# A change to a kernel

A Trainium2 kernel in raw Bass. Each change is traced through the code before it is run; then its result is given, and at the end why.

## The inputs

From the reference program:

~~~python
kernel_name = 'mk_vit_tower_cls_d1_tok_img2048_r4_5ffa75'
~~~

The reference program's inputs, by name, type and shape:

~~~text
x: float32 [8, 256, 64, 2]
cls_tok: float32 [1, 1, 512]
L0_tok_log_dt: float32 [256]
L0_tok_B_ri: float32 [256, 64, 2]
L0_tok_inv_A_real: float32 [256, 64]
L0_tok_A_imag: float32 [256, 64]
L0_attn_c_attn_w: float32 [576, 512]
L0_attn_c_attn_b: float32 [576]
L0_attn_c_proj_w: float32 [512, 512]
L0_attn_c_proj_b: float32 [512]
L0_ffn_router_w: float32 [32, 512]
L0_ffn_expert_bias: float32 [32]
L0_ffn_gate_w: float32 [32, 256, 512]
L0_ffn_up_w: float32 [32, 256, 512]
L0_ffn_down_w: float32 [32, 512, 256]
L0_ffn_shared_gate_w: float32 [256, 512]
L0_ffn_shared_up_w: float32 [256, 512]
L0_ffn_shared_down_w: float32 [512, 256]
~~~

## The kernel

This version passes the check below. Parts that the changes do not touch are left out, as marked.

~~~python
from contextlib import ExitStack
import numpy as np
import concourse.bass as bass
from concourse import mybir
NCH = 8
SEQ = 512
DM = 512
HD = 32
EPS = 1e-5
NEXP = 32
FF = 256
ALPHA = 7.0
NT = 17
TOKENS = 128 * (NT - 1) + NCH
SLOTS = TOKENS * 4 // 128 + NEXP
NS = SLOTS + 5
# ... lines 17 to 26 left out
    done(V.scalar_tensor_tensor(out=t, in0=k, scalar=-LN2_HI, in1=t, op0=ALU.mult, op1=ALU.add))
    done(V.scalar_tensor_tensor(out=t, in0=k, scalar=-LN2_LO, in1=t, op0=ALU.mult, op1=ALU.add))
# ... lines 29 to 35 left out
        done(V.scalar_tensor_tensor(out=k, in0=k, scalar=1 / fact[n], in1=t, op0=ALU.add, op1=ALU.mult))
    done(V.scalar_tensor_tensor(out=out, in0=k, scalar=1.0, in1=scale.bitcast(mybir.dt.float32), op0=ALU.add, op1=ALU.mult))
def ssm_stage(nc, T, H, preload):
# ... lines 39 to 48 left out
    with ExitStack() as ctx:
        sb = lambda name, shape, dt=f32: ctx.enter_context(nc.sbuf_tensor(name, shape, dt))
        sem = lambda name: ctx.enter_context(nc.semaphore(name))
# ... lines 52 to 124 left out
            def done(ins):
                steps[0] += 1
                ins.then_inc(dve_step, 1)
                dve.wait_ge(dve_step, steps[0])
# ... lines 129 to 214 left out
def attention_inputs(nc, ctx, T, H):
# ... lines 216 to 222 left out
    tiles = {n: ctx.enter_context(nc.sbuf_tensor("at_" + n, s, mybir.dt.float32)) for n, s in shapes.items()}
    loads = [(t[:], T[n].partition_broadcast(128) if n == "bo" else T[n]) for n, t in tiles.items()]
    return tuple(tiles.values()), loads + [(H[:, NT - 1, :], T["cls"].partition_broadcast(128))]
def attention_stage(nc, T, H, inputs):
    f32, bf16, fr = mybir.dt.float32, mybir.dt.bfloat16, mybir.dt.float32r
    ALU, ACT, AX = mybir.AluOpType, mybir.ActivationFunctionType, mybir.AxisListType
    KC = DM // 128
    NB = 4
    STEPS = 2 * NB
    ITERS = NCH // NB
    GROUPS = 4 * STEPS
    NK = 1 + 2 * 128
    CLS = 2 * NCH
    SCALE = float(HD) ** -0.5
# ... lines 237 to 259 left out
    with ExitStack() as ctx:
        sb = lambda name, shape, dt=f32: ctx.enter_context(nc.sbuf_tensor("at_" + name, shape, dt))
        pb = lambda name, shape, dt=f32: ctx.enter_context(nc.psum_tensor("at_" + name, shape, dt))
        sem = lambda name: ctx.enter_context(nc.semaphore("at_" + name))
        watt, wo, bias, bo, ident, maskf, selh, selv, quad = inputs
# ... lines 265 to 268 left out
        mv = sb("mv", [128, 2, 2])
        ve = sb("ve", [128, 2])
        rstd = sb("rstd", [128, 2])
# ... lines 272 to 280 left out
        xT = sb("xT", [128, KC, 128])
# ... lines 282 to 300 left out
        xn_ready = sem("xn_ready")
# ... lines 302 to 317 left out
        with nc.Block() as block:
            @block.tensor
            def _(pe):
# ... lines 321 to 337 left out
                with pe.Fori(0, ITERS) as it:
                    def project_in(b):
                        for p in range(2):
                            bank, uses = transposed(it, ("x", b, p))
                            pe.wait_ge(xn_ready, it * (2 * NB) + 2 * b + p + 2)
                            pe.wait_ge(tp_free[bank], uses)
# ... lines 344 to 346 left out
                            last.then_inc(tp_full[bank], 1)
                        for p in range(2):
                            bank, uses = transposed(it, ("x", b, p))
                            pe.wait_ge(tp_free[bank], uses + 1)
# ... lines 351 to 360 left out
                        bank, uses = transposed(it, ("v", b, 0))
                        pe.wait_ge(qk_free, it * QK_USES + QK[("qkv", b, 5)] + 3)
                        pe.wait_ge(tp_free[bank], uses)
# ... lines 364 to 366 left out
                        last.then_inc(tp_full[bank], 1)
                    def scores(n, j):
                        b, p, g = n // 2, n % 2, 4 * n + j
                        for m in range(4):
                            pe.wait_ge(exp_done, it * (4 * GROUPS) + 4 * g + m + 1)
# ... lines 372 to 382 left out
                            nc.tensor.matmul(S[m][:, keys - 128:keys], identb[:], maskb[:], start=False, stop=True,
                                             skip_group_check=True).then_inc(sc_full, 1)
                    def transpose_probs(g):
                        n, j = divmod(g, 4)
                        pe.wait_ge(exp_done, it * (4 * GROUPS) + 4 * g + 8)
                        for kc in range(1 + n % 2):
                            bank, uses = transposed(it, ("p", g, kc))
                            pe.wait_ge(tp_free[bank], uses)
# ... lines 391 to 393 left out
                            last.then_inc(tp_full[bank], 1)
                        pe.wait_ge(tp_full[bank], uses)
                        pe.sem_inc(pg_read, 1)
                    def context(n):
                        b, p = n // 2, n % 2
                        bank, uses = transposed(it, ("r", n, 0))
                        pe.wait_ge(rec_ready, it * STEPS + n + 1)
                        pe.wait_ge(p0_done, it * GROUPS + 4 * n + 6)
                        pe.wait_ge(tp_free[bank], uses)
                        pe.sem_inc(turn, 1)
                        nc.tensor.transpose(tp[bank][:, 0:128], r2[:, n % 2, :], ident[:]).then_inc(tp_full[bank], 1)
# ... lines 405 to 414 left out
                        pe.wait_ge(tp_free[bank], uses + 1)
# ... lines 416 to 449 left out
            def _(act):
                A = nc.scalar
                A.copy(wh[:], watt[:]).then_inc(wh_ready, 1)
                A.copy(oh[:], wo[:]).then_inc(wh_ready, 1)
                act.wait_ge(cls_step, 1)
                A.copy(xT[:], tp[0][:].rearrange("p (k t) -> p k t", k=KC)).then_inc(act_step, 1)
# ... lines 456 to 463 left out
                A.activation(kT[:, 1, 0:1], qk[:, 0:1], ACT.Identity, bias=bias[:, 4:5]).then_inc(act_step, 1)
                A.activation(v0[:], qk[:, 128:256], ACT.Identity, bias=bias[:, 5:6]).then_inc(act_step, 1)
# ... lines 466 to 468 left out
                with act.Fori(0, ITERS) as it:
                    def evacuate(use, dst, view):
                        bank, uses = transposed(it, use)
                        if bank == 0:
                            act.wait_ge(tp_full[0], uses)
                            A.copy(dst, view(tp[0])).then_inc(tp_free[0], 1)
                    def project_in(b):
                        for p in range(2):
                            bank, uses = transposed(it, ("x", b, p))
                            act.wait_ge(tp_full[bank], uses)
                            A.copy(xh[:, :, 128 * p:128 * p + 128],
                                   tp[bank][:].rearrange("p (k t) -> p k t", k=KC)).then_inc(xh_ready, 1)
                        for m in range(6):
# ... lines 482 to 489 left out
                            if m < 4:
                                A.activation(qT[:, b % 2, m, :], src, ACT.Identity, bias=bias[:, m:m + 1],
                                             scale=SCALE).then_inc(qk_free, 1)
                            else:
                                dst = kT[:, b % 2, 1:NK] if m == 4 else vT[:]
                                A.activation(dst, src, ACT.Identity, bias=bias[:, m:m + 1]).then_inc(qk_free, 1)
                        evacuate(("v", b, 0), vtok[:, b % 2], lambda t: t[:, 0:256].rearrange("p (k d) -> p k d", k=2)[:, :, 0:HD])
                    def probs(n, j):
                        g = 4 * n + j
                        act.wait_ge(pg_read, it * GROUPS + g + 1)
                        act.wait_ge(p0_done, it * GROUPS + g + 1)
                        for m in range(4):
                            keys = 129 if n % 2 == 0 else NK
                            act.wait_ge(max_done, it * (4 * GROUPS) + 4 * g + m + 1)
# ... lines 504 to 513 left out
                    def context(n):
# ... lines 515 to 517 left out
                        A.copy(rb[:], qk[:]).then_inc(qk_free, 1)
                    def split_context(n):
                        act.wait_ge(ctx_ready, it * STEPS + n + 2)
                        A.copy(ch[:], ctxT[:]).then_inc(ch_ready, 1)
# ... lines 522 to 536 left out
            def _(dve):
# ... lines 538 to 544 left out
                def moments(tiles, count):
# ... lines 546 to 549 left out
                    for q in range(len(tiles)):
                        V.bn_aggr(mv[:, q, :], st6[:, q, :]).then_inc(aggr, 1)
                    dve.wait_ge(aggr, count)
                    dve.sem_inc(dve_turn, 1)
                    V.tensor_scalar(ve[:, 0:len(tiles)], mv[:, 0:len(tiles), 1], 1.0, EPS, ALU.mult, ALU.add).then_inc(var_ready, 1)
                def normalize(q, h):
                    V.tensor_scalar(xn[:, q, :], h, mv[:, q, 0:1], rstd[:, q:q + 1], ALU.subtract, ALU.mult).then_inc(xn_ready, 1)
# ... lines 557 to 560 left out
                V.tensor_tensor(wl[:], watt[:], wh[:].bitcast(f32), ALU.subtract).then_inc(wl_ready, 1)
# ... lines 562 to 565 left out
                V.tensor_tensor(H[:, CLS, :], H[:, CLS, :], bo[:], ALU.add).then_inc(dve_step, 1)
                dve.wait_ge(dve_step, 3)
                V.tensor_tensor(H[:, CLS, :], H[:, CLS, :], qk[:], ALU.add).then_inc(dve_step, 1)
# ... lines 569 to 572 left out
                with dve.Fori(0, ITERS) as it:
                    def evacuate(use, dst, view):
                        bank, uses = transposed(it, use)
# ... lines 576 to 580 left out
                    def batch_moments(b):
                        k = it * (2 * NB) + 2 * b
                        dve.wait_ge(xn_ready, k + 1)
                        dve.sem_inc(dve_turn, 1)
                        moments([tile(b, 0), tile(b, 1)], k + 3)
                    def rows(b):
                        k = it * (2 * NB) + 2 * b
                        dve.wait_ge(rstd_ready, it * NB + b + 2)
                        for p in range(2):
                            if b == 0:
                                dve.wait_ge(cls_step, 1)
                            else:
                                bank, uses = transposed(it, ("x", b - 1, p))
                                dve.wait_ge(tp_full[bank], uses)
                            dve.sem_inc(dve_turn, 1)
                            normalize(p, tile(b, p))
                    def first_column(g):
# ... lines 598 to 600 left out
                        dve.wait_ge(exp_done, it * (4 * GROUPS) + 4 * g + 8)
# ... lines 602 to 604 left out
                    def project_in(b):
                        for p in range(2):
                            bank, uses = transposed(it, ("x", b, p))
                            dve.wait_ge(xh_ready, it * (2 * NB) + 2 * b + p + 1)
                            part = xh[:, :, 128 * p:128 * p + 128]
                            V.tensor_tensor(xl[:, :, 128 * p:128 * p + 128],
                                            tp[bank][:].rearrange("p (k t) -> p k t", k=KC), part.bitcast(f32),
                                            ALU.subtract).then_inc(tp_free[bank], 1)
                        evacuate(("v", b, 0), vtok[:, b % 2], lambda t: t[:, 0:256].rearrange("p (k d) -> p k d", k=2)[:, :, 0:HD])
                    def maxima(n, j):
                        g = 4 * n + j
                        for m in range(4):
                            keys = 129 if n % 2 == 0 else NK
                            dve.wait_ge(sc_full, it * (4 * GROUPS) + 4 * g + m + 1)
                            dve.wait_ge(exp_done, it * (4 * GROUPS) + 4 * g + m + 1)
# ... lines 620 to 627 left out
                    def reciprocals(n):
                        dve.wait_ge(exp_done, it * (4 * GROUPS) + 16 * n + 16 + 4)
# ... lines 630 to 635 left out
                    def split_context(n):
                        dve.wait_ge(ch_ready, it * STEPS + n + 1)
                        dve.sem_inc(dve_turn, 1)
                        V.tensor_tensor(cl[:], ctxT[:], ch[:].bitcast(f32), ALU.subtract).then_inc(ctx_split, 1)
# ... lines 640 to 674 left out
            def _(pool):
                P = nc.gpsimd
# ... lines 677 to 680 left out
                P.tensor_scalar(bias[:, 0:4], bias[:, 0:4], SCALE, None, ALU.mult).then_inc(pool_step, 2)
# ... lines 682 to 684 left out
                P.tensor_tensor(ol[:], wo[:], oh[:].bitcast(f32), ALU.subtract).then_inc(wl_ready, 1)
# ... lines 686 to 689 left out
                with pool.Fori(0, ITERS) as it:
                    def rows(b):
                        for p in range(2):
                            k = it * (2 * NB) + 2 * b + p
                            pool.wait_ge(xn_ready, k + 2)
                            pool.sem_inc(pool_turn, 1)
                            h = H[:, bass.ds(k, 1), :].rearrange("q o d -> q (o d)")
                            P.tensor_tensor(h, h, bo[:], ALU.add).then_inc(hb_ready, 1)
                    def split_keys(b):
                        pool.wait_ge(qk_free, it * QK_USES + QK[("qkv", b, 5)] + 3)
                        pool.sem_inc(pool_turn, 1)
                        P.tensor_copy(qh[:, b % 2], qT[:, b % 2, :, 128:256]).then_inc(high_ready, 1)
                        P.tensor_copy(kp[:, 0], kT[:, b % 2]).then_inc(high_ready, 1)
                        pool.wait_ge(high_ready, it * (3 * NB) + 3 * b + 2)
                        pool.sem_inc(pool_turn, 1)
                        P.tensor_tensor(ql[:, b % 2], qT[:, b % 2, :, 128:256], qh[:, b % 2].bitcast(f32), ALU.subtract)
                        P.tensor_tensor(kp[:, 1], kT[:, b % 2], kp[:, 0].bitcast(f32), ALU.subtract).then_inc(high_ready, 1)
                        pool.wait_ge(high_ready, it * (3 * NB) + 3 * b + 3)
                        pool.sem_inc(pool_turn, 1)
                        for part, k_ in enumerate((kh, kl)):
                            P.tensor_tensor(k_[:, b % 2], kp[:, part].bitcast(f32).unsqueeze(1).to_broadcast([128, 4, NK + 1]),
                                            quad[:].unsqueeze(2).to_broadcast([128, 4, NK + 1]), ALU.mult).then_inc(keys_ready, 1)
# ... lines 712 to 715 left out
                        split_keys(b)
def route_stage(nc, T, H, slot_info, slot_rows):
    f32, bf16, i32, u32 = mybir.dt.float32, mybir.dt.bfloat16, mybir.dt.int32, mybir.dt.uint32
    ALU, ACT, AX = mybir.AluOpType, mybir.ActivationFunctionType, mybir.AxisListType
    KC = DM // 128
# ... lines 721 to 728 stand in the diff
        sb = lambda name, shape, dt=f32: ctx.enter_context(nc.sbuf_tensor("rt_" + name, shape, dt))
        sem = lambda name: ctx.enter_context(nc.semaphore("rt_" + name))
        ident = sb("ident", [128, 128])
        upf = sb("upf", [128, 128])
        upper = sb("upper", [128, 128], bf16)
        onesb = sb("onesb", [128, 128], bf16)
        iota = sb("iota", [128, 128])
        rowid = sb("rowid", [128, 1])
        isrow = sb("isrow", [128, 1])
        rw = sb("rw", [128, KC, NE])
        eb = sb("eb", [128, NE])
        sgu = sb("sgu", [128, KC, 2 * FF])
        sdn = sb("sdn", [128, FC, DM])
        mhalf = sb("mhalf", [128, 1])
        zero = sb("zero", [128, DM + NE])
        st6 = sb("st6", [128, NT, 6])
        mv = sb("mv", [128, NT, 2])
        ve = sb("ve", [128, NT])
        rstd = sb("rstd", [128, NT])
# ... lines 748 to 754 stand in the diff
        top = sb("top", [128, NT, 8])
        topi = sb("topi", [128, NT, 8], u32)
        topf = sb("topf", [128, NT, 8])
        pick = sb("pick", [128, NT, 4, NE], bf16)
        mask = sb("mask", [128, NT, NE], bf16)
        tsum = sb("tsum", [128, NT, 1])
        cnt = sb("cnt", [128, 6, NE])
        cnti = sb("cnti", [128, NE], i32)
# ... lines 763 to 782 stand in the diff
        tab, rowp = bank[6], bank[7]
        in_ready, w_ready, zero_done, x2_done, acc_done = (sem(n) for n in ("in_ready", "w_ready", "zero_done", "x2_done", "acc_done"))
# ... lines 785 to 791 stand in the diff
        gu_full, gu_taken, gate_ready, silu_ready, act_ready = (sem(n) for n in ("gu_full", "gu_taken", "gate_ready", "silu_ready", "act_ready"))
        y_full, y_taken, down_done = sem("y_full"), sem("y_taken"), sem("down_done")
        info_ready, row_full, rank_read = sem("info_ready"), sem("row_full"), sem("rank_read")
        with nc.Block() as block:
            @block.sync
            def _(sp):
                for dst, name in ((ident[:], "ident"), (upf[:], "upper"), (iota[:], "iota"), (rowid[:], "rowid"), (isrow[:], "isrow")):
                    sp.dma_start(dst, T[name]).then_inc(in_ready, 16)
                sp.dma_start(rw[:], T["router"]).then_inc(in_ready, 16)
# ... lines 801 to 805 left out
                sp.dma_start(T["acc"][TOKENS:TOKENS + 128, :], zero[:, 0:DM]).then_inc(zero_done, 16)
                sp.wait_ge(probs_ready, 1)
                for t in range(NT):
                    n = 128 if t < CLS else TOKENS - 128 * CLS
                    sp.dma_start(T["x2"][128 * t:128 * t + n, :], xa[0:n, t, :]).then_inc(x2_done, 16)
                for t in range(NT):
                    n = 128 if t < CLS else TOKENS - 128 * CLS
                    sp.wait_ge(y_taken, t + 1)
                    sp.dma_start(T["acc"][128 * t:128 * t + n, :], H[0:n, t, :]).then_inc(acc_done, 16)
                sp.wait_ge(zero_done, 32)
                sp.wait_ge(x2_done, 16 * NT)
                sp.wait_ge(acc_done, 16 * NT)
            @block.tensor
            def _(pe):
                M = nc.tensor.matmul
# ... lines 821 to 827 stand in the diff
                            last = nc.tensor.transpose(tx[t % 2][:, 128 * kc:128 * kc + 128],
                                                       xa[:, t, 128 * kc:128 * kc + 128], ident[:])
# ... lines 830 to 858 stand in the diff
                    n = 128 * len(tiles)
                    if q:
                        pe.wait_ge(gu_taken, q)
                    for m in range(2 * FC):
                        for kc in range(KC):
                            last = M(gu[m][:, 0:n], sgu[:, kc, 128 * m:128 * m + 128],
                                     xT[:, kc, 128 * tiles[0]:128 * tiles[0] + n], start=(kc == 0), stop=(kc == KC - 1))
                    last.then_inc(gu_full, 1)
                def down(q):
                    pe.wait_ge(act_ready, q + 1)
                    for k, t in enumerate(GROUPS[q]):
                        if t >= 2:
                            pe.wait_ge(y_taken, t - 1)
                        for c in range(FC):
                            last = M(yb[t % 2][:], actT[q % 2][:, c, 128 * k:128 * k + 128], sdn[:, c, :],
                                     start=(c == 0), stop=(c == FC - 1))
                        last.then_inc(y_full, 1)
                    pe.wait_ge(y_full, GROUPS[q][-1] + 1)
# ... lines 877 to 888 stand in the diff
                gate_up(2)
                pe.wait_ge(mask_ready, 1)
                flat = mask[:].rearrange("p t e -> p (t e)")
                M(rank[0][:], upper[:], flat[:, 0:512], start=True, stop=False, skip_group_check=True)
                for d in range(1, NT - 1):
                    M(rank[0][:, NE * d:512], onesb[:], flat[:, 0:512 - NE * d], start=False, stop=(d == NT - 2),
                      skip_group_check=True)
                M(rank[1][:, 0:NE], upper[:], mask[:, NT - 1, :], start=True, stop=False, skip_group_check=True)
                for t in range(NT - 1):
                    M(rank[1][:, 0:NE], onesb[:], mask[:, t, :], start=False, stop=(t == NT - 2), skip_group_check=True)
                for t in range(NT):
                    last = M(rank[1][:, NE:2 * NE], onesb[:], mask[:, t, :], start=False, stop=(t == NT - 1),
                             skip_group_check=True)
                last.then_inc(rank_full, 1)
# ... lines 903 to 915 stand in the diff
                             skip_group_check=True)
                last.then_inc(row_full, 1)
# ... lines 918 to 946 stand in the diff
                steps = [0]
                def done(ins):
                    steps[0] += 1
                    ins.then_inc(dve_step, 1)
                    dve.wait_ge(dve_step, steps[0])
# ... lines 952 to 957 left out
                def moments(part):
                    for t in part:
                        V.bn_stats(st6[:, t, :], H[:, t, :]).then_inc(dve_step, 1)
                    steps[0] += len(part)
                    dve.wait_ge(dve_step, steps[0])
                    for t in part:
                        V.bn_aggr(mv[:, t, :], st6[:, t, :]).then_inc(dve_step, 1)
                    steps[0] += len(part)
                    dve.wait_ge(dve_step, steps[0])
# ... lines 967 to 976 stand in the diff
                    if k >= 1:
                        normalize(k - 1)
                dve.wait_ge(in_ready, 7 * 16)
                V.tensor_copy(upper[:], upf[:])
                def clipped(q):
                    n = 128 * len(GROUPS[q])
                    dve.wait_ge(gu_full, q + 1)
                    if q:
                        dve.wait_ge(silu_ready, q)
                    for c in range(FC):
                        last = V.tensor_scalar(gc[:, c, 0:n], gu[c][:, 0:n], -ALPHA, ALPHA, ALU.max, ALU.min)
                    last.then_inc(gate_ready, 1)
                    for c in range(FC):
                        last = V.tensor_scalar(uc[:, c, 0:n], gu[FC + c][:, 0:n], -ALPHA, ALPHA, ALU.max, ALU.min)
                    last.then_inc(gu_taken, 1)
                    dve.wait_ge(gu_taken, q + 1)
# ... lines 993 to 1013 stand in the diff
                exponential(V, done, e, e, s, p, scale)
                done(V.tensor_scalar(s, e, 2.0, None, ALU.add))
                done(V.reciprocal(s2, s))
                done(V.tensor_tensor(s, e, s2, ALU.mult))
# ... lines 1018 to 1031 left out
                done(V.tensor_tensor(w[0][:], score[:], eb[:].unsqueeze(1).to_broadcast([128, NT, NE]), ALU.add))
# ... lines 1033 to 1043 left out
                for k in range(4):
                    V.tensor_tensor(pick[:, :, k, :], iota[:, 0:NE].unsqueeze(1).to_broadcast([128, NT, NE]),
                                    topf[:, :, k:k + 1].to_broadcast([128, NT, NE]), ALU.is_equal).then_inc(dve_step, 1)
# ... lines 1047 to 1059 left out
                V.tensor_tensor(xa[:, :, DM:], w[1][:], tsum[:].to_broadcast([128, NT, NE]), ALU.mult).then_inc(probs_ready, 1)
# ... lines 1061 to 1063 left out
                done(V.tensor_copy(n_, rank[1][:, NE:2 * NE]))
# ... lines 1065 to 1068 left out
                for k in range(5):
                    d = 1 << k
                    V.tensor_copy(dst[:, 0:d], src[:, 0:d])
                    done(V.tensor_tensor(dst[:, d:], src[:, d:], src[:, :NE - d], ALU.add))
                    src, dst = dst, (tmp_ if dst is end_ else end_)
                end_ = src
                done(V.tensor_tensor(cnt[:, 4, :], end_, tiles_, ALU.subtract))
                done(V.tensor_scalar(cnt[:, 4, :], cnt[:, 4, :], 128.0, None, ALU.mult))
                V.tensor_tensor(w[0][:, 0:NT - 1, :], rank[0][:].rearrange("p (t e) -> p t e", e=NE),
                                cnt[:, 4, :].unsqueeze(1).to_broadcast([128, NT - 1, NE]), ALU.add)
                V.tensor_tensor(w[0][:, NT - 1, :], rank[1][:, 0:NE], cnt[:, 4, :], ALU.add).then_inc(rank_read, 1)
                dve.wait_ge(rank_read, 1)
# ... lines 1081 to 1089 left out
                V.tensor_copy(posf[:, 0].rearrange("p t k -> p (t k)"), pi(1))
                done(V.tensor_copy(posf[:, 1].rearrange("p t k -> p (t k)"), pi(2)))
                V.tensor_scalar(posf[:, 0, CLS, :], posf[:, 0, CLS, :], 1.0, isrow[:], ALU.add, ALU.mult).then_inc(dve_step, 1)
                steps[0] += 1
                dve.wait_ge(dve_step, steps[0])
                V.tensor_scalar(posf[:, 0, CLS, :], posf[:, 0, CLS, :], -1.0, None, ALU.add).then_inc(pos_ready, 1)
                dve.wait_ge(pos_ready, 1)
                V.tensor_scalar(info[:, 0, :], end_, rowid[:], None, ALU.is_le)
                done(V.tensor_scalar(info[:, 1, :], tiles_, 0.0, None, ALU.is_gt))
# ... lines 1099 to 1116 stand in the diff
                V.tensor_scalar(spare[:], rowid[:], float(TOKENS + 128), None, ALU.add).then_inc(dve_step, 1)
                steps[0] += 1
                dve.wait_ge(dve_step, steps[0])
                done(V.scalar_tensor_tensor(out=tabf[:, 2, :], in0=tabf[:, 0, :], scalar=spare[:], in1=tabf[:, 1, :],
                                            op0=ALU.mult, op1=ALU.add))
                done(V.tensor_copy(slot_rows[:], tabf[:, 2, :]))
                dve.wait_ge(row_full, 1)
                V.tensor_scalar(infor[:, 0, :], rowp[0:1, 0:128], float(NE - 1), None, ALU.min)
                done(V.tensor_scalar(infor[:, 3, :], rowp[0:1, 0:128], float(NE), None, ALU.is_lt))
# ... lines 1126 to 1139 left out
            def _(pool):
                P = nc.gpsimd
                pool.wait_ge(dve_step, 2)
                for k, part in enumerate(STATS):
                    r = slice(part[0], part[-1] + 1)
# ... lines 1145 to 1156 stand in the diff
    KC = DM // 128
    FC = FF // 128
    ITERS = SLOTS // UN
    WCOLS = KC * 2 * FF + FC * DM
    assert UN == WBUF and SLOTS % UN == 0
    with ExitStack() as ctx:
        sb = lambda name, shape, dt=f32: ctx.enter_context(nc.sbuf_tensor("ex_" + name, shape, dt))
        sem = lambda name: ctx.enter_context(nc.semaphore("ex_" + name))
        ident = sb("ident", [128, 128])
# ... lines 1166 to 1168 left out
        xg = [sb(f"xg{n}", [128, DM + NEXP]) for n in range(4)]
        share = sb("share", [128, 4])
        xT = [sb(f"xT{n}", [128, KC, 128]) for n in range(2)]
        gc = sb("gc", [128, FF])
        uc = sb("uc", [128, FF])
        sil = sb("sil", [128, FF])
        act_ = sb("act", [128, FF])
        actT = sb("actT", [128, FC, 128])
        ys = [sb(f"ys{n}", [128, DM]) for n in range(2)]
        pb = lambda name: ctx.enter_context(nc.psum_tensor("ex_" + name, [128, 512], f32))
        tx, ta = pb("tx"), pb("ta")
# ... lines 1180 to 1188 left out
        gu_full, gate_ready, gu_taken, silu_ready, act_ready = (sem(n) for n in ("gu_full", "gate_ready", "gu_taken", "silu_ready", "act_ready"))
# ... lines 1190 to 1196 left out
        with nc.Block() as block:
            @block.sync
            def _(sp):
                sp.dma_start(ident[:], T["ident"]).then_inc(ident_ready, 16)
# ... lines 1201 to 1220 left out
            def _(pe):
                M = nc.tensor.matmul
# ... lines 1223 to 1246 left out
                with pe.Fori(0, ITERS) as it:
                    with used(pe, it):
                        base = weights(it * UN)
                        for n in range(UN):
# ... lines 1251 to 1257 left out
                            pe.wait_ge(act_ready, s + 1)
# ... lines 1259 to 1272 left out
            def _(act):
                A = nc.scalar
# ... lines 1275 to 1277 left out
                with act.Fori(0, ITERS) as it:
                    with used(act, it):
                        for n in range(UN):
                            s = it * UN + n
                            act.wait_ge(gate_ready, s + 1)
                            A.activation(sil[:], gc[:], ACT.Silu).then_inc(silu_ready, 1)
                            act.wait_ge(ta_full, s + 1)
                            A.copy(actT[:].rearrange("p c t -> p (c t)"), ta[:, 0:FF]).then_inc(ta_taken, 1)
# ... lines 1286 to 1288 left out
                            A.activation(ys[n % 2][:], yb[n % 2][:], ACT.Copy, scale=share[:, n:n + 1]).then_inc(y_ready, 1)
            @block.vector
            def _(dve):
                V = nc.vector
                def take_rows(n, count):
                    dve.wait_ge(tx_full, count)
                    V.tensor_copy(xT[n % 2][:].rearrange("p k t -> p (k t)"), tx[:]).then_inc(tx_taken, 1)
# ... lines 1296 to 1299 left out
                with dve.Fori(0, ITERS) as it:
                    with used(dve, it):
                        for n in range(UN):
                            s = it * UN + n
                            dve.wait_ge(gu_full, s + 1)
                            V.tensor_scalar(gc[:], gu[n % 2][:, 0:FF], -ALPHA, ALPHA, ALU.max, ALU.min).then_inc(gate_ready, 1)
                            V.tensor_scalar(uc[:], gu[n % 2][:, FF:2 * FF], -ALPHA, ALPHA, ALU.max, ALU.min).then_inc(gu_taken, 1)
                            dve.wait_ge(gu_taken, s + 2)
                            dve.wait_ge(silu_ready, s + 1)
                            V.tensor_tensor(act_[:], sil[:], uc[:], ALU.mult).then_inc(act_ready, 1)
                            take_rows(n + 2, s + 3)
            @block.gpsimd
            def _(pool):
                P = nc.gpsimd
                def gather(slot, n, count):
                    P.tensor_copy(gidx[n % 4][:], slot_rows[:, bass.ds(slot, 1)]).then_inc(idx_ready, 1)
# ... lines 1316 to 1319 left out
                def take_share(slot, n):
                    expert = pool.value_load(slot_info[0:1, bass.ds(slot * 4, 1)], min_val=0, max_val=NEXP - 1)
                    P.tensor_copy(share[:, n % 4:n % 4 + 1], xg[n % 4][:, bass.ds(expert + DM, 1)]).then_inc(share_ready, 1)
                def take_rows_index(slot, n):
                    P.tensor_copy(sidx[n % 2][:], slot_rows[:, bass.ds(slot, 1)]).then_inc(sidx_ready, 1)
# ... lines 1325 to 1364 left out
def build(nc, T):
# ... lines 1366 to 1369 left out
    with ExitStack() as ctx:
        slot_info = ctx.enter_context(nc.sbuf_tensor("slot_info", [1, 4 * 128], i32))
        slot_rows = ctx.enter_context(nc.sbuf_tensor("slot_rows", [128, NS], u32))
        with nc.sbuf_tensor("H", [128, NT, DM], f32) as H:
# ... lines 1374 to 1430 left out
~~~

## The check

Each version is built for the chip and then run in the instruction-level simulator with its race detector on. The run must end, and the outputs must be finite and agree with the reference within bounds. A version can fail by a data race, a semaphore race, a deadlock, NaN or inf, wrong values, a read of memory that it has not written, or a refusal by the build. The simulator fills memory that was never written with NaN and refuses most reads of bytes that still belong to an earlier tile. The race detector takes semaphore waits and drains, with what follows from them, as order. Queue order serves between TensorE's matmuls and transposes, except in the row-tile case below; on another engine it does not order a compute instruction's write after an earlier compute instruction's read, whatever the distance. It also counts as data races, when nothing orders them, two engines on one PSUM bank and 32-partition quadrant, reads included; two matmuls from different row tiles of one tiling mode into one bank and quadrant; and two Pool instructions in which different Q7 cores both read or both write the same 16 partitions, the cores being counted from each operand's start partition. A wait on an engine's compute instruction covers its earlier compute instructions. Most reads of SBUF or PSUM bytes last written under another tensor's name are refused, padding included.

## Change 1, to the kernel above

~~~diff
--- before.py
+++ after.py
@@ -721,8 +721,9 @@
     FC = FF // 128
     CLS = NT - 1
     GROUPS = [list(range(t, min(t + 4, NT))) for t in range(0, NT, 4)]
-    STATS = [range(t, min(t + 6, NT)) for t in range(0, NT, 6)]
-    SB = 6
+    STATS = [range(0, 2)] + [range(t, t + 5) for t in range(2, NT, 5)]
+    SB = 12
+    HALF = 8
     TERMS = 8
     NE = NEXP
     with ExitStack() as ctx:
@@ -748,7 +749,6 @@
         spare = sb("spare", [128, 1])
         xa = sb("xa", [128, NT, DM + NE])
         xT = sb("xT", [128, KC, NT * 128])
-        lT = sb("lT", [NE, 512])
         L = sb("L", [128, NT, NE])
         w = [sb(f"w{k}", [128, NT, NE]) for k in range(4)]
         score = sb("score", [128, NT, NE])
@@ -763,20 +763,20 @@
         pos = sb("pos", [128, NT, 4])
         posi = sb("posi", [128, 3, NT * 4], i32)
         posf = sb("posf", [128, 2, NT, 4])
-        rowsel = sb("rowsel", [128, SB, 4, 128], bf16)
+        rowsel = sb("rowsel", [128, NT, 4, 128], bf16)
         slotsel = sb("slotsel", [128, SB, 4, 2, NS], bf16)
-        eqs = sb("eqs", [128, 4, NS])
+        eqs = sb("eqs", [128, 4, 4, NS], bf16)
+        nmr = sb("nmr", [128, NT])
         info = sb("info", [128, 3, NE])
         infoc = sb("infoc", [128, 2])
         infor = sb("infor", [1, 5, 128])
         infoi = sb("infoi", [1, 128], i32)
         tabf = sb("tabf", [128, 3, NS])
-        sil = sb("sil", [128, FC, 512])
         gc = sb("gc", [128, FC, 512])
         uc = sb("uc", [128, FC, 512])
         actT = [sb(f"actT{n}", [128, FC, 512]) for n in range(2)]
         bank = [ctx.enter_context(nc.psum_tensor(f"rt_p{k}", [128, 512], f32)) for k in range(8)]
-        tx, lg, lt = bank[0:2], bank[2], bank[3]
+        tx, lg = bank[0:2], bank[2:4]
         gu = bank[0:4]
         rank = bank[6:8]
         yb = bank[4:6]
@@ -785,7 +785,9 @@
         dve_step = sem("dve_step")
         var_ready, rstd_ready, xn_ready = sem("var_ready"), sem("rstd_ready"), sem("xn_ready")
         tx_full, tx_taken = sem("tx_full"), sem("tx_taken")
-        lg_full, lg_taken, lt_full, lt_taken = sem("lg_full"), sem("lg_taken"), sem("lt_full"), sem("lt_taken")
+        lg_full, lg_taken = sem("lg_full"), sem("lg_taken")
+        shift_ready, xa_ready, eq_ready, eq_read = sem("shift_ready"), sem("xa_ready"), sem("eq_ready"), sem("eq_read")
+        rowsel_late = sem("rowsel_late")
         sp_ready, root_ready = sem("sp_ready"), sem("root_ready")
         probs_ready, mask_ready, rank_full = sem("probs_ready"), sem("mask_ready"), sem("rank_full")
         pos_ready, rowsel_ready, slotsel_ready, table_used = sem("pos_ready"), sem("rowsel_ready"), sem("slotsel_ready"), sem("table_used")
@@ -821,7 +823,7 @@
                 pe.wait_ge(in_ready, 7 * 16)
                 def transpose_rows(q):
                     for t in GROUPS[q]:
-                        pe.wait_ge(xn_ready, t + 1)
+                        pe.wait_ge(xa_ready if t % 2 else xn_ready, t // 2 + 1)
                         if t >= 2:
                             pe.wait_ge(tx_taken, t - 1)
                         for kc in range(KC):
@@ -830,29 +832,20 @@
                         last.then_inc(tx_full, 1)
                 def logits(q):
                     tiles = GROUPS[q]
-                    n = 128 * len(tiles)
                     pe.wait_ge(tx_taken, tiles[-1] + 1)
-                    if q:
-                        pe.wait_ge(lg_taken, q)
-                    for kc in range(KC):
-                        last = M(lg[0:NE, 0:n], rw[:, kc, :], xT[:, kc, 128 * tiles[0]:128 * tiles[0] + n],
-                                 start=(kc == 0), stop=(kc == KC - 1))
+                    if q >= 2:
+                        pe.wait_ge(lg_taken, q - 1)
+                    for k, t in enumerate(tiles):
+                        for kc in range(KC):
+                            last = M(lg[q % 2][:, NE * k:NE * k + NE], xT[:, kc, 128 * t:128 * t + 128], rw[:, kc, :],
+                                     start=(kc == 0), stop=(kc == KC - 1), skip_group_check=True)
                     last.then_inc(lg_full, 1)
-                def transpose_logits(q):
-                    pe.wait_ge(lg_taken, q + 1)
-                    if q:
-                        pe.wait_ge(lt_taken, q)
-                    for k in range(len(GROUPS[q])):
-                        last = nc.tensor.transpose(lt[:, NE * k:NE * k + NE], lT[:, 128 * k:128 * k + 128], ident[0:NE, 0:NE])
-                    last.then_inc(lt_full, 1)
-                for q in range(len(GROUPS) + 2):
+                for q in range(len(GROUPS) + 1):
                     if q < len(GROUPS):
                         transpose_rows(q)
-                    if q >= 2:
-                        transpose_logits(q - 2)
-                    if 1 <= q <= len(GROUPS):
+                    if q >= 1:
                         logits(q - 1)
-                pe.wait_ge(lt_taken, len(GROUPS))
+                pe.wait_ge(lg_taken, len(GROUPS))
                 pe.wait_ge(w_ready, 32)
                 def gate_up(q):
                     tiles = GROUPS[q]
@@ -877,12 +870,15 @@
                     pe.sem_inc(down_done, 1)
                 def table(tiles):
                     for t in tiles:
-                        pe.wait_ge(rowsel_ready, t + 1)
+                        if t < HALF:
+                            pe.wait_ge(rowsel_ready, t + 1)
+                        else:
+                            pe.wait_ge(rowsel_late, t + 1 - HALF)
                         pe.wait_ge(slotsel_ready, t + 1)
                         for k in range(4):
-                            last = M(tab[:, 0:2 * NS], rowsel[:, t % SB, k, :], slotsel[:, t % SB, k].rearrange("p a s -> p (a s)"),
+                            last = M(tab[:, 0:2 * NS], rowsel[:, t, k, :], slotsel[:, t % SB, k].rearrange("p a s -> p (a s)"),
                                      start=(t == 0 and k == 0), stop=(t == NT - 1 and k == 3))
-                        last.then_inc(table_used, 1)
+                    last.then_inc(table_used, 1)
                 gate_up(0)
                 gate_up(1)
                 down(0)
@@ -903,13 +899,12 @@
                 down(1)
                 gate_up(3)
                 down(2)
-                pe.wait_ge(rank_read, 1)
-                table(range(0, SB))
                 gate_up(4)
                 down(3)
-                table(range(SB, 2 * SB))
+                pe.wait_ge(rank_read, 1)
+                table(range(0, HALF))
                 down(4)
-                table(range(2 * SB, NT))
+                table(range(HALF, NT))
                 pe.wait_ge(info_ready, 1)
                 for k in range(2):
                     last = M(rowp[0:1, 128 * k:128 * k + 128], infoc[:, k:k + 1], ident[:], start=(k == 0), stop=True,
@@ -918,29 +913,51 @@
             @block.scalar
             def _(act):
                 A = nc.scalar
-                for q in range(len(GROUPS) + 2):
+                def normalize(t):
+                    k = [p for p, part in enumerate(STATS) if t in part][0]
+                    act.wait_ge(shift_ready, k + 1)
+                    A.activation(xa[:, t, 0:DM], H[:, t, :], ACT.Identity, bias=nmr[:, t:t + 1],
+                                 scale=rstd[:, t:t + 1]).then_inc(xa_ready, 1)
+                normalize(1)
+                for q in range(len(GROUPS) + 1):
                     if q < len(GROUPS):
                         for t in GROUPS[q]:
+                            if t % 2 == 0 and t + 3 < NT:
+                                normalize(t + 3)
                             act.wait_ge(tx_full, t + 1)
                             A.copy(xT[:, :, 128 * t:128 * t + 128],
                                    tx[t % 2][:].rearrange("p (k t) -> p k t", k=KC)).then_inc(tx_taken, 1)
-                    if q >= 2:
-                        tiles = GROUPS[q - 2]
-                        act.wait_ge(lt_full, q - 1)
+                    if q >= 1:
+                        tiles = GROUPS[q - 1]
+                        act.wait_ge(lg_full, q)
                         A.copy(L[:, tiles[0]:tiles[-1] + 1, :].rearrange("p t e -> p (t e)"),
-                               lt[:, 0:NE * len(tiles)]).then_inc(lt_taken, 1)
-                    if 1 <= q <= len(GROUPS):
-                        n = 128 * len(GROUPS[q - 1])
-                        act.wait_ge(lg_full, q)
-                        A.copy(lT[:, 0:n], lg[0:NE, 0:n]).then_inc(lg_taken, 1)
+                               lg[(q - 1) % 2][:, 0:NE * len(tiles)]).then_inc(lg_taken, 1)
+                def select_slots(g):
+                    tiles = GROUPS[g]
+                    act.wait_ge(eq_ready, g + 1)
+                    if tiles[0] >= SB:
+                        act.wait_ge(table_used, 1)
+                    t0 = tiles[0] % SB
+                    A.activation(slotsel[:, t0:t0 + len(tiles), :, 0, :], eqs[:, 0:len(tiles)], ACT.Copy,
+                                 scale=rowid[:]).then_inc(eq_read, 1)
+                    for k, t in enumerate(tiles):
+                        A.activation(slotsel[:, t % SB, :, 1, :], eqs[:, k], ACT.Copy, scale=float(t + 1)).then_inc(slotsel_ready, 1)
+                    act.wait_ge(eq_read, g + 1)
                 for q, tiles in enumerate(GROUPS):
                     n = 128 * len(tiles)
+                    if q == 3:
+                        select_slots(0)
+                        select_slots(1)
                     act.wait_ge(gate_ready, q + 1)
-                    A.activation(sil[:, :, 0:n], gc[:, :, 0:n], ACT.Silu).then_inc(silu_ready, 1)
+                    A.activation(gc[:, :, 0:n], gc[:, :, 0:n], ACT.Silu).then_inc(silu_ready, 1)
                     if q == 0:
                         act.wait_ge(sp_ready, 1)
                         A.activation(score[:].rearrange("p t e -> p (t e)"), w[2][:].rearrange("p t e -> p (t e)"),
                                      ACT.Sqrt).then_inc(root_ready, 1)
+                    if q == 3:
+                        select_slots(2)
+                for g in range(3, len(GROUPS)):
+                    select_slots(g)
             @block.vector
             def _(dve):
                 V = nc.vector
@@ -967,10 +984,15 @@
                     V.tensor_scalar(ve[:, part[0]:part[-1] + 1], mv[:, part[0]:part[-1] + 1, 1], 1.0, EPS,
                                     ALU.mult, ALU.add).then_inc(var_ready, 1)
                 def normalize(k):
+                    part = STATS[k]
+                    r = slice(part[0], part[-1] + 1)
                     dve.wait_ge(rstd_ready, k + 1)
-                    for t in STATS[k]:
-                        V.tensor_scalar(xa[:, t, 0:DM], H[:, t, :], mv[:, t, 0:1], rstd[:, t:t + 1],
-                                        ALU.subtract, ALU.mult).then_inc(xn_ready, 1)
+                    V.scalar_tensor_tensor(out=nmr[:, r], in0=mv[:, r, 0], scalar=-1.0, in1=rstd[:, r],
+                                           op0=ALU.mult, op1=ALU.mult).then_inc(shift_ready, 1)
+                    for t in part:
+                        if t % 2 == 0:
+                            V.tensor_scalar(xa[:, t, 0:DM], H[:, t, :], mv[:, t, 0:1], rstd[:, t:t + 1],
+                                            ALU.subtract, ALU.mult).then_inc(xn_ready, 1)
                 for k in range(len(STATS) + 1):
                     if k < len(STATS):
                         moments(STATS[k])
@@ -993,21 +1015,24 @@
                     dve.wait_ge(silu_ready, q + 1)
                     if q >= 2:
                         dve.wait_ge(down_done, q - 1)
-                    V.tensor_tensor(actT[q % 2][:, :, 0:n], sil[:, :, 0:n], uc[:, :, 0:n], ALU.mult).then_inc(act_ready, 1)
+                    V.tensor_tensor(actT[q % 2][:, :, 0:n], gc[:, :, 0:n], uc[:, :, 0:n], ALU.mult).then_inc(act_ready, 1)
                 def add_shared(q, half):
                     for t in GROUPS[q][2 * half:2 * half + 2]:
                         dve.wait_ge(y_full, t + 1)
                         V.tensor_tensor(H[:, t, :], H[:, t, :], yb[t % 2][:], ALU.add).then_inc(y_taken, 1)
-                def select_slots(tiles):
-                    for t in tiles:
-                        if t >= SB:
-                            dve.wait_ge(table_used, t - SB + 1)
-                        done(V.tensor_tensor(eqs[:], iota[:, 0:NS].unsqueeze(1).to_broadcast([128, 4, NS]),
-                                             posf[:, 0, t, :].unsqueeze(2).to_broadcast([128, 4, NS]), ALU.is_equal))
-                        done(V.tensor_scalar(slotsel[:, t % SB, :, 0, :], eqs[:], rowid[:], None, ALU.mult))
-                        V.tensor_scalar(slotsel[:, t % SB, :, 1, :], eqs[:], float(t + 1), None, ALU.mult).then_inc(slotsel_ready, 1)
-                        dve.wait_ge(slotsel_ready, t + 1)
-                dve.wait_ge(lt_taken, len(GROUPS))
+                def match_slots(g):
+                    tiles = GROUPS[g]
+                    r, n = slice(tiles[0], tiles[-1] + 1), len(tiles)
+                    if g:
+                        dve.wait_ge(slotsel_ready, GROUPS[g - 1][-1] + 1)
+                        dve.wait_ge(eq_read, g)
+                    V.tensor_tensor(eqs[:, 0:n], iota[:, 0:NS].unsqueeze(1).unsqueeze(1).to_broadcast([128, n, 4, NS]),
+                                    posf[:, 0, r, :].unsqueeze(3).to_broadcast([128, n, 4, NS]), ALU.is_equal).then_inc(eq_ready, 1)
+                def match_rows(tiles):
+                    r, n = slice(tiles[0], tiles[-1] + 1), len(tiles)
+                    V.tensor_tensor(rowsel[:, r], iota[:].unsqueeze(1).unsqueeze(1).to_broadcast([128, n, 4, 128]),
+                                    posf[:, 1, r, :].unsqueeze(3).to_broadcast([128, n, 4, 128]), ALU.is_equal).then_inc(rowsel_ready, n)
+                dve.wait_ge(lg_taken, len(GROUPS))
                 e, s, s2, p = (flat(x) for x in w)
                 scale = flat(w[2]).bitcast(i32)
                 done(V.scalar_tensor_tensor(out=e, in0=flat(L), scalar=-1.0, in1=flat(L), op0=ALU.mult, op1=ALU.min))
@@ -1099,18 +1124,21 @@
                 done(V.tensor_tensor(info[:, 2, :], info[:, 0, :], info[:, 1, :], ALU.mult))
                 V.tensor_reduce(out=infoc[:, 0:1], in_=info[:, 0, :], axis=AX.X, op=ALU.add)
                 V.tensor_reduce(out=infoc[:, 1:2], in_=info[:, 2, :], axis=AX.X, op=ALU.add).then_inc(info_ready, 1)
+                match_slots(0)
+                match_rows(GROUPS[0])
+                match_slots(1)
+                match_rows(GROUPS[1])
                 clipped(3)
                 add_shared(2, 0)
-                select_slots(range(0, SB))
                 add_shared(2, 1)
+                match_slots(2)
                 clipped(4)
                 add_shared(3, 0)
-                select_slots(range(SB, 2 * SB))
                 add_shared(3, 1)
-                select_slots(range(2 * SB, 2 * SB + 3))
+                match_slots(3)
+                match_slots(4)
                 add_shared(4, 0)
-                select_slots(range(2 * SB + 3, NT))
-                dve.wait_ge(table_used, NT)
+                dve.wait_ge(table_used, 2)
                 V.tensor_scalar(tabf[:, 0, :], tab[:, NS:2 * NS], 0.0, None, ALU.is_equal)
                 done(V.tensor_scalar(tabf[:, 1, :], tab[:, NS:2 * NS], 128.0, -128.0, ALU.mult, ALU.add))
                 done(V.tensor_tensor(tabf[:, 1, :], tabf[:, 1, :], tab[:, 0:NS], ALU.add))
@@ -1145,12 +1173,10 @@
                     pool.wait_ge(var_ready, k + 1)
                     P.tensor_tensor(rstd[:, r], ve[:, r], mhalf[:].to_broadcast([128, len(part)]), ALU.pow).then_inc(rstd_ready, 1)
                 pool.wait_ge(pos_ready, 1)
-                for t in range(NT):
-                    if t >= SB:
-                        pool.wait_ge(table_used, t - SB + 1)
+                for t in range(HALF, NT):
                     for k in range(4):
-                        last = P.tensor_scalar(rowsel[:, t % SB, k, :], iota[:], posf[:, 1, t, k:k + 1], None, ALU.is_equal)
-                    last.then_inc(rowsel_ready, 1)
+                        last = P.tensor_scalar(rowsel[:, t, k, :], iota[:], posf[:, 1, t, k:k + 1], None, ALU.is_equal)
+                    last.then_inc(rowsel_late, 1)
 def expert_stage(nc, T, slot_info, slot_rows):
     f32, i32 = mybir.dt.float32, mybir.dt.uint32
     ALU, ACT = mybir.AluOpType, mybir.ActivationFunctionType
~~~

### Trace

1. Hunks in order.
 - Constants: STATS becomes 0-1, 2-6, 7-11, 12-16; SB 6→12; HALF=8.
 - Buffers: lT and sil go; rowsel holds 17 tiles, slotsel 12; eqs is bf16 with 4 tiles; nmr is new; lg takes banks 2 and 3.
 - Semaphores: lt_* go; shift_ready, xa_ready, eq_ready, eq_read, rowsel_late arrive.
 - PE: odd tiles wait on xa_ready; logits come out token-major; transpose_logits goes; table waits change, and table_used counts calls.
 - PE order: table(0-7) after down(3), table(8-16) after down(4).
 - ACT: normalize, in-place Silu, select_slots.
 - DVE: nmr, even tiles only, match_slots, match_rows, new tail order.
 - Pool: rowsel for tiles 8..16 only.

2. Normalization. DVE `normalize(k)` waits rstd_ready k+1, writes nmr, increments shift_ready, then does even tiles. `bn_aggr` results were waited on through dve_step, so mv is settled. ACT runs normalize(1), then 3 at t=0, 5 at t=2, …, 15 at t=12. PE at t=1 wants xa_ready 1, at t=3 wants 2, at t=15 wants 8; even t=16 wants xn_ready 9, and nine even tiles exist. ACT's rstd read follows from Pool's rstd_ready, waited by DVE before shift_ready. In these printed lines DVE waits on nothing from ACT, so no cycle is seen. Later x2 DMAs read ACT's xa: normalize(15) → xa_ready → PE → tx_full → ACT → lg_taken → DVE → probs_ready. Ordered.

3. Logits. Output is `lg[q % 2][:, NE*k:NE*k+NE]`, stationary 128 tokens, moving 32 columns, both from SBUF. Does start=True for k=1 spoil k=0? The Trainium skill says that the flag clears bits over the bank and leaves data, and k=0's four matmuls are already issued in order. The values stand. Bank reuse at q=2 waits lg_taken 1, q=4 waits 3: each is the ACT copy of group q-2. Group 4 copies 32 columns, all written. Before gate_up, `pe.wait_ge(lg_taken, len(GROUPS))` protects banks 2 and 3; tx copies were waited on inside logits.

4. Space, since growth is large. Old removed: 2048+1616+4096+6144+9696 = 23600. New: rowsel 17408, slotsel 19392 (NS=101), eqs 3232, nmr 68 = 40100. Others: H 34816, slot tables 2452, identities to eb 2696, sgu+sdn 12288, mhalf+zero 2180, statistics and spare 684, xa 36992, xT 34816, L/w/score 13056, top* 1632, pick+mask 5440, tsum/cnt/cnti 964, pos* 1632, info* and tabf 4676, gc/uc/actT 16384: 170708. Total is 210808 against about 212,800. Padding small tensors to 32 bytes adds roughly 330, leaving about 1.7 KB. It fits from the printed allocations; the hidden lines of build cannot be counted.

5. In-place Silu on gc. ACT rewrites gc[0:n] after gate_ready; DVE reads it after silu_ready q+1. Does clipped(q+1) overwrite gc while the previous product may still read it? DVE queue order does not order a write after a read. uc has had the same reader and a writer right behind gc's with no wait between, so for the earlier groups the question for gc is the question already present for uc; some of those intervening lines are hidden.
 For clipped(3)→clipped(4) the old `done` calls of select_slots are gone. `silu_ready` 4 and `gu_full` 5 do not follow the product.

6. Continuing: add_shared(2,0) is issued after that product, and its tile-8 add raises y_taken to 9. In down(2), t=10 runs `pe.wait_ge(y_taken, t - 1)`, that is 9, before raising y_full to 11. DVE's add_shared(2,1) waits y_full 11. A wait on tile 8's add covers the earlier product, so both gc and uc are safe before clipped(4).

7. Other waits removed with select_slots: actT still waits down_done q-1; yb is guarded by y_taken; tabf is first written after table_used 2. posf's last write is waited on through pos_ready, and posf[:,1] through done.

8. eqs handoff. match_slots(0) raises eq_ready to 1; ACT writes half 0 (eq_read 1) and four half-1 writes (slotsel_ready 4). match_slots(1) waits slotsel_ready 4 and eq_read 1, so every eqs reader is finished. Middle: match_slots(2) wants 8 and 2. Last: match_slots(4) wants 16 and 4. PE waiting slotsel_ready t+1 also covers the earlier half-0 write on ACT.

9. Slot reuse. Tiles 12..15 use slots 0..3 and tile 16 slot 4. select_slots(3) and (4) wait table_used 1, raised by the last matmul of table(0-7). Slots 8..11 are not touched. rowsel has one slot per tile, so Pool's dropped table_used waits guard nothing now; DVE writes 0..7 and Pool 8..16, disjoint. rowsel_ready goes 4, 8; rowsel_late 1..9, matching t+1-8.

10. Deadlock walk. ACT before Silu 3 needs eq_ready 1 and 2, which DVE issues before clipped(3); match_slots(1) needs only select_slots(0). Then gate_ready 4, Silu 3, product, act_ready 4. DVE's match_slots(2) precedes clipped(4), and ACT's select_slots(2) precedes Silu 4. PE: down(3) at t=12 wants y_taken 11, supplied by add_shared(2,1); t=15 wants 14, by add_shared(3,0). Then table(0-7) needs slotsel_ready 8 and rowsel_ready 8, already due. table_used 1 frees select_slots(3); match_slots(4) follows; down(4) wants y_taken 15, given by add_shared(3,1). table(8-16) raises table_used to 2. No cycle.

11. PSUM banks and rank_read. rank_read is still waited on before the first tab write to bank 6, and nothing else in the PE lines writes bank 6 between. tab accumulation starts only at t=0,k=0 and stays alone in its bank; rowp is in bank 7.

12. Operands. match_* use [128,n,4,x]: partition plus three free dims, within the three 3-D patterns of the tensor-tensor layout. ACT Copy with a [128,1] scale is already used for share. rowid up to 127 and t+1 up to 17 are exact in bf16. rowid's load reaches ACT through DVE's in_ready wait and eq_ready. `then_inc(..., n)` has a like in `pool_step, 2`.

13. Weighing. No certain fault was found. The riskiest new access is the gc write in clipped(4), closed by `pe.wait_ge(y_taken, t - 1)` at t=10 followed by y_full 11. Residual risks are the narrow SBUF margin and rounding of the affine normalization near routing ties. The forecast is a pass.

Verdict before the run: it passes the check (chance of passing: 81 in 100).

### Result

The version passed the check. It also gave the right result on a Trainium2 chip.

## Why change 1 passed

A near version deadlocked:

~~~text
DeadlockException: Deadlock detected!
simulate(): machine quiescent with 27 timeline(s) still parked — deadlock:
  core 0 I-5893: parked on SemWait { wait: SyncWait { sync_type: semaphore, id: 179, ant_name: Some("rt_y_taken"), wait_mode: sem_ge_imm, wait_value: Some(9), wait_reg: None }, receive_overhead_ns: 0 }
  core 0 I-6248: parked on SemWait { wait: SyncWait { sync_type: semaphore, id: 179, ant_name: Some("rt_y_taken"), wait_mode: sem_ge_imm, wait_value: Some(9), wait_reg: None }, receive_overhead_ns: 29 }
[cut]
~~~

From that version to this one:

~~~diff
--- before.py
+++ after.py
@@ -946,4 +946,7 @@
                 for q, tiles in enumerate(GROUPS):
                     n = 128 * len(tiles)
+                    if q == 3:
+                        select_slots(0)
+                        select_slots(1)
                     act.wait_ge(gate_ready, q + 1)
                     A.activation(gc[:, :, 0:n], gc[:, :, 0:n], ACT.Silu).then_inc(silu_ready, 1)
@@ -953,6 +956,5 @@
                                      ACT.Sqrt).then_inc(root_ready, 1)
                     if q == 3:
-                        for g in range(3):
-                            select_slots(g)
+                        select_slots(2)
                 for g in range(3, len(GROUPS)):
                     select_slots(g)
~~~

The place most easily broken is the order of ACT around group 3. DVE runs `match_slots(0)`, `match_rows(GROUPS[0])` and `match_slots(1)` before `clipped(3)`. Inside `match_slots(1)` it waits for slotsel_ready 4 and eq_read 1, which only ACT's `select_slots(0)` raises. ACT's Silu for group 3 waits `act.wait_ge(gate_ready, q + 1)`, that is 4, raised only in `clipped(3)`. The passing order puts `select_slots(0)` and `select_slots(1)` before that wait, so they need only eq_ready 1 and 2, which DVE raises without `clipped(3)`.

The near version ran all three calls after the Silu. There ACT holds at gate_ready 4 and DVE at slotsel_ready 4, a cycle of two in-order engines. The message names neither wait, as it is cut. It shows two timelines parked on rt_y_taken 9. That value comes from tile 8 in `add_shared(2, 0)`, which follows `clipped(3)` on DVE. The waiters are likely PE at t=10 in `down(2)` and the sync queue at t=8. This agrees with DVE stopped before that point.

The third call may stay after the Silu: `match_slots(2)` comes after `clipped(3)` and before `clipped(4)`. The deciding rule, that each engine's waits stop its later instructions, is read from the code.

The trace in hindsight. Step 10 decided it: its "ACT before Silu 3 needs eq_ready 1 and 2" and "match_slots(1) needs only select_slots(0)" are the pairing that the near version broke. One claim is false: step 5 says that `gu_full` 5 does not follow the product. `gate_up(4)`, which raises it, comes on PE after `down(2)`, whose t=10 waits y_taken 9, and tile 8's add comes after the group 3 product on DVE. So `clipped(4)`'s own wait on gu_full 5 already orders its gc and uc writes after that product. Step 6's other route through the same wait holds too, so the verdict does not change. The recounts agree: 210808 bytes in step 4, slotsel_ready 8 and 16 in step 8, y_taken 11, 14 and 15 in step 10. Step 4 left build's hidden lines uncounted and its padding figure was an estimate; the build accepting the kernel settles the space doubt. Step 5 left the earlier groups partly to hidden lines, and the clean run of the race detector settles that for the simulator. The doubt in step 13 about rounding near routing ties is settled for the test's inputs, on the chip as well.

To carry over. When work moves from one in-order engine to another and comes back through a one-buffer handoff, list each engine's waits in program order, and check that the consumer's call stands before any wait whose increment the producer issues only after the next handoff.
